# A change to a kernel

A Trainium2 kernel in raw Bass. Each change is traced through the code before it is run; then its result is given, and at the end why.

## The inputs

From the reference program:

~~~python
kernel_name = 'mk_seq_preln_d1_jaxref_r8_c5e590'
~~~

The reference program's inputs, by name, type and shape:

~~~text
L0_attn_x: float32 [8, 256, 256]
L0_attn_wq: float32 [256, 16, 128]
L0_attn_wk: float32 [256, 16, 128]
L0_attn_wv: float32 [256, 16, 128]
L0_attn_wo: float32 [16, 128, 256]
L0_ffn_gate_w: float32 [8, 256]
L0_ffn_w1: float32 [8, 256, 176]
L0_ffn_w3: float32 [8, 256, 176]
L0_ffn_w2: float32 [8, 176, 256]
L0_ffn_sw1: float32 [256, 352]
L0_ffn_sw3: float32 [256, 352]
L0_ffn_sw2: float32 [352, 256]
~~~

## The kernel

This version passes the check below. Parts that the changes do not touch are left out, as marked.

~~~python
from contextlib import ExitStack
import itertools
import numpy as np
import concourse.bass as bass
from concourse import mybir
# ... lines 6 to 11 stand in the diff
P = 128
B, S, D = 8, 256, 256
N, H = 16, 128
DC = D // P
ST = S // P
G, GH = 4, 4
GW = GH * H
NT = B * ST
E, I = 8, 176
SI = 2 * I
UW = 2 * I
# ... lines 23 to 26 left out
NSTAGE = 5
CH = 512
# ... lines 29 to 31 left out
GE = 3 * DC * GW
# ... lines 33 to 36 left out
TOP = 2
PAIRS = TOP * B * S
# ... lines 39 to 44 stand in the diff
NL = NJ - NF
NM = max(NF, NL)
TURN, GATE, RANK = 3, 4, 9
BY_POOL = 12
XSLOTS = 4
ESLOTS, NEAR = 12, 4
# ... lines 51 to 53 left out
RW = D + 1
DCONST = E * E + 16 + 2 * NM + E
def build(nc, x, wq, wk, wv, wo, gate_w, w1, w3, w2, sw1, sw3, sw2, cos_t, sin_t, mask_t, ident_t,
          order_t, base_t, own_t, route_t, plan_t, zero_t, out):
    ctx = ExitStack()
    with ctx:
        def sb(name, shape, dt=F32):
            return ctx.enter_context(nc.sbuf_tensor(name, shape, dt))
        def sem(name):
            return ctx.enter_context(nc.semaphore(name))
        resid = sb("resid", [P, NT, D])
# ... lines 65 to 71 stand in the diff
        v_late = [sb(f"v_late{a}", [P, GW]) for a in range(2)]
        cosn = sb("cosn", [P, S])
# ... lines 74 to 80 left out
        mv = sb("mv", [P, ST, 2])
        vare = sb("vare", [P, ST])
        rstd = sb("rstd", [P, ST])
        mhalf = sb("mhalf", [P, ST])
# ... lines 85 to 91 stand in the diff
        route = sb("route", [P, 2 * E * E + TOP * E])
        base = sb("base", [P, E])
        pair = sb("pair", [P, 2, ST * E])
        rank = sb("rank", [P, ST * E])
        pick = sb("pick", [P, TOP, ST * E])
        member = sb("member", [P, ST * E], F32R)
        prod = sb("prod", [P, 2, TOP, ST * E])
        red = sb("red", [P, 2, TOP, ST])
        slot = sb("slot", [P, TOP, ST], I32)
        own = sb("own", [P, ST])
        gaps = sb("gaps", [P, NT])
# ... lines 103 to 120 left out
        ups_s = [whl[0][:, b * US:(b + 1) * US].rearrange("p (u c m) -> p u c m", u=2, c=DC) for b in range(2)]
        d0 = 2 * US
        DE = 4 * D
        downs_e = whl[0][:, d0:d0 + E * DE].rearrange("p (e k m) -> p e k m", e=E, k=2)
        UE = 2 * DC * UW
        ups_e = [whl[1][:, 0:E * UE].rearrange("p (e b c m) -> p b e c m", e=E, b=2, c=DC)[:, b] for b in range(2)]
        ends = (d0 + E * DE, E * UE)
        downs_s = [whl[b][:, ends[b]:ends[b] + SB * D].rearrange("p (n d) -> p n d", n=SB) for b in range(2)]
        assert max(ends) + SB * D <= G * GE
        back = [whl[1][:, t * TOP * D:(t + 1) * TOP * D].bitcast(F32) for t in range(NT)]
# ... lines 131 to 142 stand in the diff
                   for t in (stage_all[:, rows_at:rows_at + DC * P], cosn[:, :], sinn[:, :], whl[1][:, G * GE - DC * P:G * GE].bitcast(F32))]
        assert max(ends) + SB * D <= G * GE - DC * P
        xs_t = [t[:, :].rearrange("p (a c s) -> p a c s", a=2, c=DC) for t in xnt_all]
# ... lines 146 to 160 stand in the diff
        first_tiles = work[:, 1024 - 2 * NF:1024].bitcast(I32).rearrange("p (a j) -> p a j", a=2)
        late_tiles = mask[:, D - 2 * NL:D].bitcast(I32).rearrange("p (a j) -> p a j", a=2)
# ... lines 163 to 168 stand in the diff
        bank = [ctx.enter_context(nc.psum_tensor(f"bank{a}", [P, 512], F32)) for a in range(8)]
        def cut(a, inner):
            return bank[a][:, :].rearrange("p (a b) -> p a b", b=inner)
        p_qk = [cut(0, S), cut(1, S)]
        p_v = bank[2]
        p_s = [cut(3, S), cut(4, S)]
        p_t = cut(5, P)
        p_o = cut(6, S)
        p_y = cut(7, D)
        p_turn = [cut(a, P) for a in (3, 4, 7)]
# ... lines 179 to 181 left out
        def p_us(t, u):
            return bank[((0, 1), (2, 3), (4, 5), (0, 1))[t][u] if t < S1 else 1 - u]
# ... lines 184 to 190 stand in the diff
        ident_in = sem("ident_in")
        tables_in = sem("tables_in")
# ... lines 193 to 197 left out
        staged = [sem(f"staged{a}") for a in range(NSTAGE)]
# ... lines 199 to 201 left out
        kept = [sem(f"kept{a}") for a in range(2)]
# ... lines 203 to 237 left out
        y_ps = sem("y_ps")
# ... lines 239 to 242 left out
        xn2_done = sem("xn2_done")
# ... lines 244 to 250 left out
        rank_done = sem("rank_done")
        pick_done = sem("pick_done")
# ... lines 253 to 259 stand in the diff
        scattered = sem("scattered")
        planned = sem("planned")
# ... lines 262 to 273 left out
        as_ps = sem("as_ps")
        as_hi = sem("as_hi")
# ... lines 276 to 283 stand in the diff
        sil_e_done = sem("sil_e_done")
        acts_e_done = sem("acts_e_done")
# ... lines 286 to 291 left out
        came = [sem(f"came{a}") for a in range(NT)]
# ... lines 293 to 303 left out
        def wait_pieces(eng, n):
            for who in range(2):
                wait(eng, w_lo[who], lo_count(n, who))
# ... lines 307 to 342 left out
        NATT = len(pieces)
# ... lines 344 to 372 left out
        NP = len(pieces)
        def kept_count(k):
            return sum(16 * len(kept_at[m]) for m in range(k % 2, k + 1, 2))
# ... lines 376 to 383 left out
        FIRST, LAST = 0, B - 1
# ... lines 385 to 395 left out
        def wait(eng, s, value):
            if not isinstance(value, int) or value > 0:
                eng.wait_ge(s, value)
        def rope_sum(eng, h):
            a = h % 2
            eng.tensor_tensor(roped[:, a], rope_cos[:, a], rope_sin[:, a], ALU.add).then_inc(rope_add, 1)
        block = ctx.enter_context(nc.Block())
        @block.sync
        def _(sp):
            x_t = x.rearrange("b (t p) d -> p (b t) d", p=P)
            sp.dma_start(resid[:, 0:ST, :], x_t[:, 0:ST, :]).then_inc(x_in, 16)
            sp.dma_start(ident[:, :], ident_t).then_inc(ident_in, 16)
# ... lines 408 to 414 left out
            def clear(k, half):
                wait(sp, cleared, 16 * len(cleared_parts))
                rows, some = slice(k * S, min((k + 1) * S, REGION)), slice(half * E // 2, (half + 1) * E // 2)
                here = xs_d[0:E * REGION, :].rearrange("(e r) d -> e r d", e=E)[some, rows, :]
                zero = zero_t[0:E * S, :].rearrange("(e r) d -> e r d", e=E)[some]
                sp.dma_start(here, zero[:, 0:rows.stop - rows.start, :]).then_inc(cleared, 16)
# ... lines 421 to 427 left out
            for n in range(NATT):
# ... lines 429 to 434 left out
                if n == 13:
# ... lines 436 to 438 left out
                    sp.dma_start(own[:, :], own_t).then_inc(own_in, 16)
# ... lines 440 to 443 left out
                if n in X_AFTER:
                    b = 1 + X_AFTER.index(n)
                    sp.dma_start(resid[:, b * ST:(b + 1) * ST, :], x_t[:, b * ST:(b + 1) * ST, :]).then_inc(
# ... lines 447 to 450 left out
            def keep(k):
                sp.wait_ge(w_lo[1], lo_count(NATT + k + 1, 1))
                for part, there in kept_at[k]:
                    sp.dma_start(there, part).then_inc(kept[k % 2], 16)
# ... lines 455 to 465 left out
            assert not parts_left
            sp.wait_ge(cleared, 16 * len(cleared_parts))
            sp.dma_start(xs_d[E * REGION:XROWS, :], zero_t[E * S:, :]).then_inc(cleared, 16)
            CLEARED = 16 * (len(cleared_parts) + 1)
            def free(g):
                sp.wait_ge(qk_ps, LAST * N + (g + 1) * GH)
                sp.wait_ge(v_ps, LAST * 2 * G + 2 * (g + 1))
            def part_in(a, lo, hi, done):
                sp.dma_start(whl[a][:, lo:hi].bitcast(F32), w_d[a, :, lo:hi]).then_inc(done, 16)
            sp.wait_ge(blank, 48)
# ... lines 476 to 489 stand in the diff
                    sp.wait_ge(xt_stored, 16 * LAST)
                    sp.dma_start(plan_at[0][:, 0:DCONST], plan_t).then_inc(first_plan_in, 16)
                free(g)
                if g == G - 1:
# ... lines 494 to 510 left out
            sp.wait_ge(scattered, 64 * SEQS)
# ... lines 512 to 520 left out
            sp.wait_ge(scattered, 64 * B)
# ... lines 522 to 530 left out
            for n in range(YSLOTS):
                sp.wait_ge(y_out[n], 16 * len(range(n, NJ, YSLOTS)))
# ... lines 533 to 537 left out
            for t in range(NT):
# ... lines 539 to 542 left out
                sp.dma_start(out_t[:, t:t + 1, :], resid[:, t:t + 1, :]).then_inc(stored, 16)
            sp.wait_ge(stored, 16 * NT)
        @block.tensor
        def _(pe):
            def three(out, lhs, rhs, start, stop, more=False):
                for n, (a, b) in enumerate(((1, 0), (0, 0), (0, 1))):
                    mm = pe.matmul(out, lhs[a], rhs[b], start=start and n == 0, stop=stop and n == 2,
                                   skip_group_check=more)
                return mm
            def transpose_xn(b):
                pe.wait_ge(xn_done, b + 1)
                for c in range(DC):
                    for t in range(ST):
                        mm = pe.transpose(p_qk[0][:, c, t * P:(t + 1) * P],
                                          xn[:, t, c * P:(c + 1) * P], ident[:, :])
                mm.then_inc(xnt_ps, 1)
            def project(h, first=False):
                for m in range(2):
                    for c in range(DC):
# ... lines 562 to 565 left out
                        mm = three(p_qk[h % 2][:, m, :], w, [xnt[b][:, c] for b in range(2)],
                                   c == 0, c == DC - 1)
                mm.then_inc(qk_ps, 1)
            def values(unit, c, into=p_v):
                g, t = unit // 2, unit % 2
                mm = three(into[:, :], [xnt[b][:, c, t * P:(t + 1) * P] for b in range(2)],
# ... lines 572 to 574 left out
            def scores(j):
# ... lines 576 to 581 left out
                if j < WHOLE:
                    mm = pe.matmul(p_s[a][:, 1, :], roped[:, a, 0, P:2 * P], roped[:, a, 1, :], start=True, stop=True)
                else:
                    mm = three(p_s[a][:, 1, :], [qkt[a][b][:, 0, P:2 * P] for b in range(2)],
                               [qkt[a][b][:, 1, :] for b in range(2)], True, True)
                mm.then_inc(s_ps, 1)
            def transpose_probs(h):
                for k in range(3):
                    mm = pe.transpose(p_t[:, k, :], prob[h % 2][:, k * P:(k + 1) * P], ident[:, :])
# ... lines 591 to 597 left out
            def output(h):
                for t in range(ST):
                    mm = three(p_y[:, t, :], [att[h % 2][b][:, t * P:(t + 1) * P] for b in range(2)],
# ... lines 601 to 697 left out
            def turn_rows(n, a):
                pe.wait_ge(xn2_done, n)
                for t in range(ST):
                    for c in range(DC):
                        mm = pe.transpose(p_turn[a][:, t * DC + c, :], xn2[:, t, c * P:(c + 1) * P], ident[:, :])
                mm.then_inc(xt2_ps, 1)
            def gate_scores(n, a):
                pe.wait_ge(xt2_cp, n)
                for t in range(ST):
                    for c in range(DC):
                        mm = pe.matmul(p_gate[a][:, t, :], xt2[:, t * DC + c, :], gate_t[:, c, :], start=c == 0,
                                       stop=c == DC - 1)
                mm.then_inc(gate_ps, 1)
# ... lines 711 to 718 left out
            def up_s(t, u):
                if u == 0:
# ... lines 721 to 724 left out
                    elif t == 1:
                        pe.wait_ge(v_hi, B * 2 * G)
# ... lines 727 to 730 left out
                    elif t == S1:
                        pe.wait_ge(acts_e_done, NJ - 1)
# ... lines 733 to 742 left out
                elif t == S1:
                    pe.wait_ge(acts_e_done, NJ)
                else:
                    pe.wait_ge(acts_s_done, t)
                for c in range(DC):
                    mm = three(p_us(t, u)[:, 0:UW], [xs_t[b][:, t % 2, c, :] for b in range(2)],
                               [ups_s[b][:, u, c, :] for b in range(2)], c == 0, c == DC - 1)
                mm.then_inc(us_ps, 1)
            def turn_s(t):
# ... lines 752 to 758 left out
                if t == S1:
                    pe.wait_ge(ae_lo, NJ)
                for k in range(SB):
                    r = min(P, SI - k * P)
                    mm = pe.transpose(p_as[t % 2][0:r, k, :], acts_s[:, t % 2, k * P:k * P + r], ident[:, :])
                mm.then_inc(as_ps, 1)
            def down_s(t):
# ... lines 766 to 771 left out
                if t == S1:
                    pe.wait_ge(ye_cp, NJ)
                elif t > 1:
                    pe.wait_ge(ys_add, t - 1)
                for k in range(SB):
                    r = min(P, SI - k * P)
# ... lines 778 to 790 stand in the diff
                    pe.wait_ge(sil_s_done, S1)
                if j == 1:
# ... lines 793 to 795 left out
                for c in range(DC):
                    mm = three(p_ue[j % 2][:, 0:UW], [xe_t[b][:, j % 2, c, :] for b in range(2)],
                               [ups_e[b][:, bass.ds(e, 1), c, :] for b in range(2)], c == 0, c == DC - 1)
                mm.then_inc(ue_ps, 1)
            def turn_e(j):
                pe.wait_ge(acts_e_done, j + 1)
                for k in range(2):
                    mm = pe.transpose(p_as[j % 2][:, k, :], acts_e[:, j % 2, k * P:(k + 1) * P], ident[:, :])
                mm.then_inc(ae_ps, 1)
            def down_e(j, e):
# ... lines 806 to 818 left out
                pe.matmul(y, both, downs_e[0:64 + E_TAIL, bass.ds(e, 1), 1, D:2 * D], start=False, stop=True).then_inc(ye_ps, 1)
# ... lines 820 to 830 left out
            for c, done in enumerate((first_ps, xnt_ps)):
                pe.transpose(p_qk[c][:, 0, P:2 * P], xn[:, 1, c * P:(c + 1) * P], ident[:, :]).then_inc(done, 1)
# ... lines 833 to 845 left out
            sequence(FIRST)
# ... lines 847 to 854 left out
            e = {}
# ... lines 856 to 870 stand in the diff
                    turn_s(3)
# ... lines 872 to 876 left out
                if j == GATE:
# ... lines 878 to 901 left out
        def _(dve):
# ... lines 903 to 908 left out
            def norm_stats(b):
                for t in range(ST):
                    op = nc.vector.bn_stats(stats[:, t, :], resid[:, b * ST + t, :])
                op.then_inc(stats_done, 1)
            def norm_mv(b):
                dve.wait_ge(stats_done, b + 1)
                for t in range(ST):
                    op = nc.vector.bn_aggr(mv[:, t, :], stats[:, t, :])
                op.then_inc(mv_done, 1)
# ... lines 918 to 924 stand in the diff
                op.then_inc(xn_done, 1)
            def rope_cosines(h):
                a = h % 2
                c = cosn[:, None, :].to_broadcast([P, 2, S])
                nc.vector.tensor_tensor(rope_cos[:, a], p_qk[a][:, :, :], c, ALU.mult)
# ... lines 930 to 936 left out
            def mask_and_max(h):
                a = h % 2
                for t, cols, keys, m in ((0, slice(0, P), slice(0, P), slice(P, 2 * P)),
                                         (1, slice(P, 3 * P), slice(0, S), slice(0, S))):
                    nc.vector.tensor_tensor_reduce(prob[a][:, cols], p_s[a][:, t, keys], mask[:, m], -SCALE, BIG,
                                                   ALU.add, ALU.min, bias[:, a, t:t + 1]).then_inc(max_done[t], 1)
# ... lines 943 to 1054 left out
            def residual(b):
                dve.wait_ge(y_ps, b * N + N)
                here = resid[:, bass.ds(b * ST, ST), :]
                nc.vector.tensor_tensor(here, here, p_y[:, :, :], ALU.add).then_inc(resid_done, 1)
            def rows_stats(n, b):
                dve.wait_ge(resid_done, n)
                for t in range(ST):
                    op = nc.vector.bn_stats(stats[:, t, :], resid[:, bass.ds(b * ST + t, 1), :])
                op.then_inc(stats2_done, 1)
            def rows_mv(n):
                dve.wait_ge(stats2_done, n)
                for t in range(ST):
                    op = nc.vector.bn_aggr(mv[:, t, :], stats[:, t, :])
# ... lines 1068 to 1079 stand in the diff
                                                 scores[:, t, :, None].to_broadcast([P, E, E]), ALU.is_gt)
                op.then_inc(above_done, 1)
            def rows_rank(n):
                dve.wait_ge(routed, (n - 1) * RP + 3)
                nc.vector.tensor_reduce(rank[:, :].rearrange("p (t e) -> p t e", t=ST), later, AX.X,
                                        ALU.add).then_inc(rank_done, 1)
                dve.wait_ge(rank_done, n)
                for t in range(ST):
                    mine = slice(t * E, (t + 1) * E)
                    op = nc.vector.tensor_tensor(pick[:, :, mine], rank[:, None, mine].to_broadcast([P, TOP, E]), wanted,
                                                 ALU.is_equal)
                op.then_inc(pick_done, 1)
            def places(n, a):
                dve.wait_ge(rank_ps, n)
                so_far = base[:, None, :].to_broadcast([P, ST, E])
                nc.vector.tensor_tensor(pair[:, 0, :].rearrange("p (t e) -> p t e", t=ST),
                                        p_rank[a].rearrange("p (t e) -> p t e", t=ST), so_far, ALU.add).then_inc(place_done, 1)
                dve.wait_ge(place_done, 2 * n - 1)
                nc.vector.tensor_tensor(base[:, :], base[:, :], p_total[a], ALU.add).then_inc(place_done, 1)
            def reduce_both(n):
                dve.wait_ge(routed, (n - 1) * RP + 5)
                nc.vector.tensor_reduce(red[:, :, :, :], prod[:, :, :, :].rearrange("p k c (t e) -> p (k c t) e", t=ST),
                                        AX.X, ALU.add).then_inc(red_done, 1)
# ... lines 1103 to 1105 left out
            def mult_s(t):
                dve.wait_ge(sil_s_done, t + 1)
                dve.wait_ge(us_ps, 2 * t + 2)
                nc.vector.tensor_tensor(acts_s[:, t % 2, :], acts_s[:, t % 2, :], p_us(t, 1)[:, 0:UW],
                                        ALU.mult).then_inc(acts_s_done, 1)
# ... lines 1111 to 1116 left out
            def add_s(t):
                dve.wait_ge(ys_ps, t + 1)
# ... lines 1119 to 1127 stand in the diff
                nc.vector.tensor_tensor(acts_e[:, j % 2, 0:I], acts_e[:, j % 2, 0:I], p_ue[j % 2][:, I:UW],
                                        ALU.mult).then_inc(acts_e_done, 1)
# ... lines 1130 to 1139 left out
            def plan_tiles(which, part):
# ... lines 1141 to 1193 left out
                if part == 6:
                    nc.vector.tensor_scalar(result[:, 0, :], tile_x, float(E - 1), 1.0, ALU.min, ALU.mult).then_inc(done, 1)
                    step(nc.vector.scalar_tensor_tensor(tile_a, tile_d, -float(P), tile_r, ALU.mult, ALU.add))
                    nc.vector.scalar_tensor_tensor(result[:, 1, :], tile_x, float(REGION), tile_a, ALU.mult,
                                                   ALU.add).then_inc(done, 1)
            def finish(t):
                dve.wait_ge(came[t], 16)
                nc.vector.scalar_tensor_tensor(resid[:, t, :], back[t][:, 0:D], wtop[:, 0, t:t + 1], resid[:, t, :],
                                               ALU.mult, ALU.add).then_inc(fin_last, 1)
                dve.wait_ge(fin_last, 2 * (t - BY_POOL) + 1)
                nc.vector.scalar_tensor_tensor(resid[:, t, :], back[t][:, D:], wtop[:, 1, t:t + 1], resid[:, t, :],
                                               ALU.mult, ALU.add).then_inc(fin_last, 1)
# ... lines 1206 to 1240 left out
            sequence(FIRST)
# ... lines 1242 to 1247 left out
            rows_mv(B)
            low_s(0)
# ... lines 1250 to 1263 stand in the diff
                    rows_low(S1 + (j - NJ + 4) // 2)
                if j > 0:
# ... lines 1266 to 1272 left out
                if j == GATE + 1:
# ... lines 1274 to 1282 left out
                if j == NF:
                    dve.wait_ge(th_done, 1)
                    nc.vector.tensor_scalar(wtop[:, 0, :], th, 0.5, 0.5, ALU.mult, ALU.add)
                    nc.vector.tensor_scalar(wtop[:, 1, :], th, -0.5, 0.5, ALU.mult, ALU.add).then_inc(wtop_done, 1)
# ... lines 1287 to 1303 left out
        def _(act):
            def split_hi(n):
                _, seen = pieces[n]
                if n == NATT:
                    wait_pieces(act, NATT)
                if n >= NATT + 2:
                    act.wait_ge(kept[n % 2], kept_count(n - NATT - 2))
# ... lines 1311 to 1314 left out
            def values_hi(unit, out=p_v):
                dst = (vbuf[unit // 2 % 2][0], v_late[unit // 2 % 2])[unit % 2]
                nc.scalar.copy(dst[:, :], out[:, :]).then_inc(v_hi, 1)
            def qkt_high(h):
                a = h % 2
                nc.scalar.copy(qkt[a][0][:, :, :], roped[:, a]).then_inc(qkt_hi, 1)
# ... lines 1321 to 1331 left out
            def xnt_high(b):
                act.wait_ge(xnt_ps, b + 1)
                nc.scalar.copy(xnt[0][:, :, :], p_qk[0][:, :, :]).then_inc(xnt_hi, 1)
            def sequence(b):
                j0 = b * N
                soon = int(b is LAST)
                for h in range(12 if b is LAST else N):
                    act.wait_ge(pt_ps, j0 + h + 1)
                    nc.scalar.copy(pt_late[:, :], p_t[:, 2, :])
                    nc.scalar.copy(pts[0][:, :, :], p_t[:, 0:2, :]).then_inc(pt_hi, 1)
# ... lines 1342 to 1357 left out
                    nc.scalar.copy(att[h % 2][0][:, :], p_o[:, h % 2, :]).then_inc(o_hi, 1)
                    if b is not FIRST:
                        if h + soon == 4:
# ... lines 1361 to 1366 stand in the diff
                        act.wait_ge(order_in, 16)
                        nc.scalar.copy(order[:, :, :], xt2[:, 0:2, :]).then_inc(order_set, 1)
            def closing():
                j0 = LAST * N
                def probs_high(h):
                    act.wait_ge(pt_ps, j0 + h + 1)
                    nc.scalar.copy(pt_late[:, :], p_t[:, 2, :])
                    nc.scalar.copy(pts[0][:, :, :], p_t[:, 0:2, :]).then_inc(pt_hi, 1)
# ... lines 1375 to 1377 left out
                def attended(h):
                    act.wait_ge(o_ps, j0 + h + 1)
                    nc.scalar.copy(att[h % 2][0][:, :], p_o[:, h % 2, :]).then_inc(o_hi, 1)
# ... lines 1381 to 1400 left out
            def rows_turned(n, a):
                act.wait_ge(xt2_ps, n)
                nc.scalar.copy(xt2[:, :, :], p_turn[a][:, :, :]).then_inc(xt2_cp, 1)
            def logits(n, a):
                act.wait_ge(gate_ps, n)
                nc.scalar.copy(pair[:, 1, :], p_gate[a].rearrange("p t e -> p (t e)")).then_inc(logit_done, 1)
            def rows_high(t):
                act.wait_ge(xs_in[t % XSLOTS], 16 * (t // XSLOTS + 1))
                if t == 0:
                    act.wait_ge(qk_ps, B * N)
                    act.wait_ge(v_ps, B * 2 * G)
                if t >= 2:
                    act.wait_ge(us_ps, 2 * t - 2)
                nc.scalar.copy(xs_t[0][:, t % 2], xs_slot[t % XSLOTS]).then_inc(xs_hi, 1)
# ... lines 1415 to 1419 left out
            def high_s(t):
# ... lines 1421 to 1423 left out
                for lo, hi, r in ((0, SB - 1, P), (SB - 1, SB, S_TAIL)):
# ... lines 1425 to 1432 stand in the diff
            def high_e(j):
                act.wait_ge(ae_ps, j + 1)
                nc.scalar.copy(act_e[0][:, j % 2], p_as[j % 2][:, 0:2, :]).then_inc(ae_hi, 1)
            def result(j):
                act.wait_ge(ye_ps, j + 1)
# ... lines 1438 to 1446 stand in the diff
                    act.wait_ge(fin_done, t - XSLOTS + 1)
                for c in range(TOP):
                    op = nc.scalar.activation(scaled[t % XSLOTS][:, c * D:(c + 1) * D], back[t][:, c * D:(c + 1) * D], ACT.Copy,
                                              scale=wtop[:, c, t:t + 1])
# ... lines 1451 to 1453 left out
            for c, (ready, done) in enumerate(((first_ps, first_hi), (xnt_ps, xnt_hi))):
                act.wait_ge(ready, 1)
                nc.scalar.copy(xnt[0][:, c, :], p_qk[c][:, 0, :]).then_inc(done, 1)
# ... lines 1457 to 1481 left out
            for j in range(NJ):
# ... lines 1483 to 1486 left out
                if j in (NJ - 4, NJ - 2):
                    rows_high(S1 + (j - NJ + 4) // 2)
# ... lines 1489 to 1495 left out
                    result(j - 2)
# ... lines 1497 to 1503 stand in the diff
            act.wait_ge(plan_done, 2)
            high_e(NJ - 1)
            silu_s(S1)
            result(NJ - 2)
            result(NJ - 1)
            for t in range(S1 + 1, NT):
                if t + 1 < NT:
# ... lines 1511 to 1520 left out
        def _(pool):
            def rsqrt(ready_sem, step_sem, done_sem, count, n):
                pool.wait_ge(ready_sem, count)
                nc.gpsimd.tensor_scalar(vare[:, 0:n], mv[:, 0:n, 1], EPS, 1.0, ALU.add, ALU.mult).then_inc(step_sem, 1)
# ... lines 1525 to 1530 left out
            def sequence(b):
                j0 = b * N
                soon = int(b is LAST)
                for h in range(13 if b is LAST else N):
# ... lines 1535 to 1538 left out
                    if b is FIRST and h == 0:
                        split_lo(10)
                        split_lo(11)
                    if b is not FIRST:
# ... lines 1543 to 1545 left out
                            first_place(b)
                        if h + soon == 11:
# ... lines 1548 to 1565 stand in the diff
                            store_turned(b, b - 1)
                        if h + soon == 7:
                            later_first(b)
                        if h + soon == 8:
                            sooner_first(b)
# ... lines 1571 to 1593 stand in the diff
                            split_lo(n)
                for n in split_now(b, N - 1):
# ... lines 1596 to 1618 left out
            def choose(n):
                pool.wait_ge(pick_done, n)
                nc.gpsimd.tensor_tensor(member[:, :], pick[:, 0, :], pick[:, 1, :], ALU.add).then_inc(routed, 1)
            def weigh(n):
                pool.wait_ge(place_done, 2 * n - 1)
                nc.gpsimd.tensor_tensor(prod[:, :, :, :], pick[:, None, :, :].to_broadcast([P, 2, TOP, ST * E]),
                                        pair[:, :, None, :].to_broadcast([P, 2, TOP, ST * E]), ALU.mult).then_inc(routed, 1)
            def address(n, b):
                pool.wait_ge(red_done, n)
                pool.wait_ge(cleared, 32 * n)
                nc.gpsimd.tensor_copy(slot[:, :, :], red[:, 0]).then_inc(routed, 1)
                nc.gpsimd.tensor_tensor(gaps[:, bass.ds(b * ST, ST)], red[:, 1, 0, :], red[:, 1, 1, :],
# ... lines 1631 to 1640 stand in the diff
                nc.gpsimd.tensor_scalar(own[:, :], own[:, :], float(TOP * S), 1.0, ALU.add, ALU.mult).then_inc(own_done, 1)
            def send(row, c, t):
                nc.gpsimd.indirect_dma_start(
                    out=xs_d, out_offset=bass.IndirectOffsetOnAxis(ap=slot[:, c, t:t + 1], axis=0),
                    in_=row, in_offset=None).then_inc(scattered, 16)
# ... lines 1646 to 1652 stand in the diff
            split_lo(4)
            pool.wait_ge(rope_mul, 1)
# ... lines 1655 to 1664 left out
            sequence(FIRST)
            pool.wait_ge(route_in, 64)
# ... lines 1667 to 1677 stand in the diff
                results_out(j, j + 1)
            later_first(B)
            sooner_first(B)
# ... lines 1681 to 1697 stand in the diff
                results_out(j, min(j + 1 + TOP * ST, NJ))
            for t in range(BY_POOL):
                pool.wait_ge(scaled_done, t + 1)
                pool.wait_ge(ys_add, t + 1)
                nc.gpsimd.tensor_tensor(resid[:, t, :], resid[:, t, :], scaled[t % XSLOTS][:, 0:D], ALU.add).then_inc(fin_first, 1)
                pool.wait_ge(fin_first, t + 1)
                nc.gpsimd.tensor_tensor(resid[:, t, :], resid[:, t, :], scaled[t % XSLOTS][:, D:], ALU.add).then_inc(fin_done, 1)
def shape_constants():
# ... lines 1706 to 1709 left out
    row, col = np.arange(P)[:, None], np.arange(P)[None, :]
# ... lines 1711 to 1743 left out
~~~

## The check

Each version is built for the chip and then run in the instruction-level simulator with its race detector on. The run must end, and the outputs must be finite and agree with the reference within bounds. A version can fail by a data race, a semaphore race, a deadlock, NaN or inf, wrong values, a read of memory that it has not written, or a refusal by the build. The simulator fills memory that was never written with NaN and refuses most reads of bytes that still belong to an earlier tile.

## Change 1, to the kernel above

~~~diff
--- before.py
+++ after.py
@@ -6,6 +6,7 @@
 F32 = mybir.dt.float32
 F32R = mybir.dt.float32r
 I32 = mybir.dt.int32
+U16 = mybir.dt.uint16
 ALU = mybir.AluOpType
 ACT = mybir.ActivationFunctionType
 AX = mybir.AxisListType
@@ -39,6 +40,7 @@
 NJ = (PAIRS - E) // P + E
 REGION = B * S + P
 XROWS = E * REGION + E * P
+HSLOTS = 6
 S1 = 4
 SEQS = 7
 NF = (TOP * SEQS * S - E * (P - 1) + P - 1) // P
@@ -65,7 +67,7 @@
         stage = sb("stage", [P, NSTAGE, CH])
         whl = [sb(f"w_{b}", [P, G * GE + N * D], F32R) for b in ("hi", "lo")]
         ident = sb("ident", [P, P])
-        xn = sb("xn", [P, ST, D])
+        xn = sb("xn", [P, ST, RW])
         xnt_all = [sb(f"xnt_{b}", [P, DC * S], F32R) for b in ("hi", "lo")]
         work = sb("work", [P, 2816])
         vbuf = [[sb(f"v_{b}{a}", [P, GW], F32R) for b in ("hi", "lo")] for a in range(2)]
@@ -85,7 +87,7 @@
         bias = sb("bias", [P, 2, ST])
         rsum = sb("rsum", [P, 2, ST])
         rinv = sb("rinv", [P, 2, ST])
-        xn2 = sb("xn2", [P, ST, RW])
+        xn2 = sb("xn2", [P, ST, D])
         xt2 = sb("xt2", [P, ST * DC, P])
         gate_t = sb("gate_t", [P, DC, E])
         order = sb("order", [P, 2, P], F32R)
@@ -131,12 +133,12 @@
         assert NT * TOP * D <= E * UE
         above, later, sooner = (xn[:, :, :].rearrange("p t d -> p (t d)")[:, a * ST * E * E:(a + 1) * ST * E * E].rearrange(
             "p (t i j) -> p t i j", t=ST, i=E) for a in range(3))
-        th = xn[:, 1, D // 2:D // 2 + NT]
-        wtop = xn[:, 1, D // 2 + NT:D // 2 + 3 * NT].rearrange("p (c t) -> p c t", c=TOP)
+        th = work[:, 784:784 + NT]
+        wtop = work[:, 800:800 + TOP * NT].rearrange("p (c t) -> p c t", c=TOP)
         before, behind = (route[:, a * E * E:(a + 1) * E * E].rearrange("p (i j) -> p i j", i=E) for a in range(2))
         wanted = route[:, 2 * E * E:].rearrange("p (c e) -> p c e", c=TOP)
         stage_all = stage[:, :, :].rearrange("p a b -> p (a b)")
-        results_at = NEAR * RW
+        results_at = NEAR * D
         rows_at = results_at + (YSLOTS - 4) * D
         assert rows_at + DC * P <= NSTAGE * CH
         xs_slot = [t.rearrange("p (c s) -> p c s", c=DC)
@@ -146,15 +148,20 @@
         acts_s = work[:, 1024:1024 + 2 * SI].rearrange("p (a m) -> p a m", a=2)
         act_s = [[t[:, 0:SB * P].rearrange("p (k m) -> p k m", k=SB) for t in two] for two in vbuf]
         acts_e = work[:, 2048:2048 + 4 * P].rearrange("p (a m) -> p a m", a=2)
-        far = G * GE
-        assert (ESLOTS - NEAR) * RW <= N * D
-        x_slot = [stage_all[:, n * RW:(n + 1) * RW] for n in range(NEAR)]
-        x_slot += [whl[1][:, far + n * RW:far + (n + 1) * RW].bitcast(F32) for n in range(ESLOTS - NEAR)]
+        x_slot = [stage_all[:, n * D:(n + 1) * D] for n in range(NEAR)]
+        x_slot += [stage_all[:, rows_at + DC * P:rows_at + DC * P + D], work[:, 0:D]]
+        assert len(x_slot) == HSLOTS and rows_at + DC * P + D <= NSTAGE * CH
+        x_halves = [t.bitcast(U16).rearrange("p (k s) -> p k s", k=2 * DC) for t in x_slot]
+        x_place = [work[:, 840 + n:841 + n] for n in range(ESLOTS)]
+        x_words = [work[:, 2560:2816], work[:, 1728:1984]]
         y_slot = [v_late[n // 2][:, n % 2 * D:(n % 2 + 1) * D] for n in range(4)]
         y_slot += [stage_all[:, results_at + n * D:results_at + (n + 1) * D] for n in range(YSLOTS - 4)]
         scaled = [stage_all[:, n * TOP * D:(n + 1) * TOP * D] for n in range(XSLOTS)]
         assert XSLOTS * TOP * D <= rows_at
         twin = work[:, DC * P:DC * P + ST * RW].rearrange("p (t d) -> p t d", t=ST)
+        late_rows = stage_all[:, 0:ST * RW].rearrange("p (t d) -> p t d", t=ST)
+        def sent_rows(n):
+            return late_rows if n == B - 1 else xn
         xe_t = [t[:, :, :].rearrange("p a (c s) -> p a c s", c=DC) for t in qkt[0]]
         act_e = [t[:, :, :].rearrange("p a (k s) -> p a k s", k=2) for t in qkt[1]]
         plan_at = (xt2[:, :, :].rearrange("p k s -> p (k s)"), mask[:, :])
@@ -163,6 +170,7 @@
         assert DCONST <= D - 2 * NL
         plan_room = (xn[:, :, :].rearrange("p t d -> p (t d)"), work[:, 1024:1728])
         xs_d = nc.dram_tensor("rows_by_expert", (XROWS, RW), F32, kind="Internal").ap()
+        xs_halves = xs_d.bitcast(U16)
         res_d = nc.dram_tensor("results_by_token", (PAIRS + E * (S + P), D), F32, kind="Internal").ap()
         w_d = nc.dram_tensor("weights_split", (2, P, G * GE), F32, kind="Internal").ap()
         xt_d = nc.dram_tensor("rows_transposed", (B, P, ST * D), F32, kind="Internal").ap()
@@ -184,7 +192,6 @@
         p_ue = [bank[0], bank[1]]
         p_as = [cut(2, P), cut(3, P)]
         p_yy = [bank[4], bank[5]]
-        p_xe = cut(6, P)
         x_in = sem("x_in")
         x1_in = sem("x1_in")
         x_rest_in = sem("x_rest_in")
@@ -253,7 +260,7 @@
         rank_ps = sem("rank_ps")
         own_in = sem("own_in")
         own_done = sem("own_done")
-        twin_done = sem("twin_done")
+        halves_done = sem("halves_done")
         place_done = sem("place_done")
         red_done = sem("red_done")
         cleared = sem("cleared")
@@ -276,8 +283,8 @@
         as_lo = sem("as_lo")
         ys_ps = sem("ys_ps")
         ys_add = sem("ys_add")
-        x_got = [sem(f"x_got{a}") for a in range(ESLOTS)]
-        xe_ps = sem("xe_ps")
+        x_got = [sem(f"x_got{a}") for a in range(HSLOTS)]
+        x_merged = sem("x_merged")
         xe_hi = sem("xe_hi")
         xe_lo = sem("xe_lo")
         ue_ps = sem("ue_ps")
@@ -476,14 +483,16 @@
             for a in range(2):
                 sp.wait_ge(kept[a], kept_count(NK - 2 + (NK + a) % 2))
             def tile_in(j):
-                if j == NEAR:
-                    sp.wait_ge(y_ps, B * N)
+                if j >= HSLOTS:
+                    sp.wait_ge(x_merged, j - HSLOTS + 1)
                 if j >= ESLOTS:
                     sp.wait_ge(y_out[(j - ESLOTS) % YSLOTS], 16 * ((j - ESLOTS) // YSLOTS + 1))
                 at = first_tiles[0:1, 1, j:j + 1] if j < NF else late_tiles[0:1, 1, j - NF:j - NF + 1]
                 row = nc.values_load(at, engines=(mybir.EngineType.SP,), min_val=0,
                                      max_val=XROWS - P, skip_runtime_bounds_check_because="a tile of the list")
-                sp.dma_start(x_slot[j % ESLOTS], xs_d[bass.ds(row, P), :]).then_inc(x_got[j % ESLOTS], 16)
+                sp.dma_start_transpose(x_halves[j % HSLOTS], xs_halves[bass.ds(row, P), 0:2 * D]).then_inc(x_got[j % HSLOTS], 16)
+                with nc.allow_non_contiguous_dma(reason="a word of each row"):
+                    sp.dma_start(x_place[j % ESLOTS], xs_d[bass.ds(row, P), D:RW]).then_inc(x_got[j % HSLOTS], 16)
             for g in range(G):
                 if g == 2:
                     sp.wait_ge(gate_ps, LAST)
@@ -778,13 +787,6 @@
                     mm = three(p_yy[t % 2][:, 0:D], [act_s[t % 2][b][0:r, k, :] for b in range(2)],
                                [downs_s[b][0:r, k, :] for b in range(2)], k == 0, k == SB - 1)
                 mm.then_inc(ys_ps, 1)
-            def turn_x(j):
-                if j >= 1:
-                    pe.wait_ge(xe_lo, j)
-                pe.wait_ge(x_got[j % ESLOTS], 16 * (j // ESLOTS + 1))
-                for c in range(DC):
-                    mm = pe.transpose(p_xe[:, c, :], x_slot[j % ESLOTS][:, c * P:(c + 1) * P], ident[:, :])
-                mm.then_inc(xe_ps, 1)
             def up_e(j, e):
                 pe.wait_ge(xe_lo, j + 1)
                 if j == 0:
@@ -856,15 +858,12 @@
             for j in range(2):
                 e[j] = tile_expert(j)
             up_s(3, 1)
-            turn_x(0)
             down_s(0)
             turn_s(2)
             pe.wait_ge(experts_in, 16 * (2 * G - 1))
             up_e(0, e[0])
             down_s(1)
             for j in range(NJ):
-                if j + 1 < NJ:
-                    turn_x(j + 1)
                 if j > 0:
                     up_e(j, e[j])
                 if j == 0:
@@ -918,7 +917,7 @@
             def norm_x(b):
                 dve.wait_ge(rstd_done, b + 1)
                 for t in range(ST):
-                    op = nc.vector.tensor_scalar(xn[:, t, :], resid[:, b * ST + t, :], mv[:, t, 0:1],
+                    op = nc.vector.tensor_scalar(xn[:, t, 0:D], resid[:, b * ST + t, :], mv[:, t, 0:1],
                                                  rstd[:, t:t + 1], ALU.subtract, ALU.mult)
                     if b is FIRST and t == 0:
                         op.then_inc(first_xn, 1)
@@ -1068,12 +1067,15 @@
                 op.then_inc(mv2_done, 1)
             def rows_norm(n, b):
                 dve.wait_ge(rstd2_done, n)
+                wait(dve, halves_done, n - 1)
                 for t in range(ST):
                     op = nc.vector.tensor_scalar(xn2[:, t:t + 1, 0:D], resid[:, bass.ds(b * ST + t, 1), :], mv[:, t, 0:1],
                                                  rstd[:, t:t + 1], ALU.subtract, ALU.mult)
                 op.then_inc(xn2_done, 1)
             def compare(n):
                 dve.wait_ge(logit_done, n)
+                if n < B:
+                    wait(dve, scattered, 64 * (n - 1))
                 scores = pair[:, 1, :].rearrange("p (t e) -> p t e", t=ST)
                 for t in range(ST):
                     op = nc.vector.tensor_tensor(above[:, t], scores[:, t, None, :].to_broadcast([P, E, E]),
@@ -1119,9 +1121,13 @@
                 if t >= BY_POOL:
                     dve.wait_ge(fin_last, 2 * (t - BY_POOL) + 2)
                 nc.vector.tensor_tensor(resid[:, t, :], resid[:, t, :], p_yy[t % 2][:, 0:D], ALU.add).then_inc(ys_add, 1)
+            def merge_x(j):
+                dve.wait_ge(x_got[j % HSLOTS], 32 * (j // HSLOTS + 1))
+                nc.vector.tensor_copy(x_words[j % 2].bitcast(U16).rearrange("p (s two) -> p two s", two=2),
+                                      x_halves[j % HSLOTS].rearrange("p (two c) s -> p two (c s)", two=2)).then_inc(x_merged, 1)
             def low_x(j):
                 dve.wait_ge(xe_hi, j + 1)
-                nc.vector.tensor_tensor(xe_t[1][:, j % 2], p_xe[:, 0:DC, :], xe_t[0][:, j % 2],
+                nc.vector.tensor_tensor(xe_t[1][:, j % 2], x_words[j % 2].rearrange("p (c s) -> p c s", c=DC), xe_t[0][:, j % 2],
                                         ALU.subtract).then_inc(xe_lo, 1)
             def mult_e(j):
                 dve.wait_ge(sil_e_done, j + 1)
@@ -1250,14 +1256,18 @@
             mult_s(2)
             low_s(1)
             mult_s(3)
+            merge_x(0)
             low_x(0)
             low_s(2)
+            merge_x(1)
             add_s(0)
             mult_e(0)
             add_s(1)
             for j in range(NJ):
                 if j + 1 < NJ:
                     low_x(j + 1)
+                if j + 2 < NJ:
+                    merge_x(j + 2)
                 if j == 0:
                     low_s(3)
                 if j in (NJ - 4, NJ - 2):
@@ -1361,6 +1371,12 @@
                             rows_turned(b, soon)
                         if h + soon == 5:
                             logits(b, soon)
+                    if b is LAST and h == 8:
+                        for a in range(2):
+                            act.wait_ge(kept[a], kept_count(NP - NATT - 2 + (NP - NATT + a) % 2))
+                        halves(b, sent_rows(b))
+                    if b is not FIRST and b is not LAST and h == 11:
+                        halves(b, sent_rows(b))
                     for n in split_now(b, h):
                         split_hi(n)
                     if b is FIRST and h == 9:
@@ -1425,8 +1441,10 @@
                     op = nc.scalar.copy(act_s[t % 2][0][0:r, lo:hi, :], p_as[t % 2][0:r, lo:hi, :])
                 op.then_inc(as_hi, 1)
             def high_x(j):
-                act.wait_ge(xe_ps, j + 1)
-                nc.scalar.copy(xe_t[0][:, j % 2], p_xe[:, 0:DC, :]).then_inc(xe_hi, 1)
+                act.wait_ge(x_merged, j + 1)
+                if j >= 2:
+                    act.wait_ge(ue_ps, j - 1)
+                nc.scalar.copy(xe_t[0][:, j % 2], x_words[j % 2].rearrange("p (c s) -> p c s", c=DC)).then_inc(xe_hi, 1)
             def silu_e(j):
                 act.wait_ge(ue_ps, j + 1)
                 nc.scalar.activation(acts_e[:, j % 2, 0:I], p_ue[j % 2][:, 0:I], ACT.Silu).then_inc(sil_e_done, 1)
@@ -1438,9 +1456,10 @@
                 if j >= YSLOTS:
                     act.wait_ge(y_out[j % YSLOTS], 16 * (j // YSLOTS))
                 nc.scalar.copy(y_slot[j % YSLOTS], p_yy[j % 2][:, 0:D]).then_inc(ye_cp, 1)
-            def copy_rows():
-                act.wait_ge(xn2_done, B)
-                nc.scalar.copy(twin[:, :, 0:D], xn2[:, :, 0:D]).then_inc(twin_done, 1)
+            def halves(n, rows):
+                act.wait_ge(xn2_done, n)
+                nc.scalar.copy(rows[:, :, 0:D].bitcast(U16).rearrange("p t (two d) -> p t two d", two=2),
+                               xn2[:, :, :].bitcast(U16).rearrange("p t (d two) -> p t two d", two=2)).then_inc(halves_done, 1)
             def scale(t):
                 act.wait_ge(came[t], 16)
                 if t >= XSLOTS:
@@ -1497,7 +1516,10 @@
                 if j == GATE:
                     logits(B, 2)
                 if j == TURN + 2:
-                    copy_rows()
+                    halves(B, twin)
+                if j == GATE + 4:
+                    act.wait_ge(pick_done, B)
+                    halves(B, xn)
                 if j == RANK + 6:
                     act.wait_ge(routed, B * RP)
                     nc.scalar.activation(th, gaps[:, :], ACT.Tanh, scale=0.5).then_inc(th_done, 1)
@@ -1548,18 +1570,16 @@
                             weigh(b)
                         if h + soon == 12:
                             address(b, b - 1)
-                        if h == 14:
+                        if h == 15:
                             second_place(b)
-                        if h == 15:
-                            next_own(b)
                     if (b is not LAST or h + 3 < N) and j0 + h + 3 >= WHOLE:
                         pool.wait_ge(qkt_hi, j0 + h + 4 - WHOLE)
                         low((h + 3) % N)
                     if h == 6 and b is not LAST:
                         rsqrt(mv_done, vare_done, rstd_done, b + 2, ST)
                     if b is not FIRST:
-                        if h == 1:
-                            wait(pool, scattered, 64 * (b - 1))
+                        if h == 0 and b > 1:
+                            send(sent_rows(b - 1)[:, 1, :], 1, 1)
                         if h == 2:
                             rsqrt(mv2_done, vare2_done, rstd2_done, b, ST)
                         if h + soon == 5:
@@ -1571,23 +1591,23 @@
                         if h + soon == 12:
                             pool.wait_ge(own_done, 3 * b - 2)
                             pool.wait_ge(routed, b * RP - 1)
-                            send(xn2[:, 0, :], 0, 0)
+                            pool.wait_ge(halves_done, b)
+                            send(sent_rows(b)[:, 0, :], 0, 0)
                         if b is LAST and h == 11:
-                            send(xn2[:, 1, :], 0, 1)
+                            send(sent_rows(b)[:, 1, :], 0, 1)
                         if b is LAST and h == 12:
                             second_place(b)
                             pool.wait_ge(own_done, 3 * b - 1)
-                            send(xn2[:, 0, :], 1, 0)
-                            send(xn2[:, 1, :], 1, 1)
+                            send(sent_rows(b)[:, 0, :], 1, 0)
+                            send(sent_rows(b)[:, 1, :], 1, 1)
                             next_own(b)
                             pool.wait_ge(xt_stored, 16 * b)
                         if b is not LAST and h == 13:
-                            send(xn2[:, 1, :], 0, 1)
-                        if h == 14:
+                            send(sent_rows(b)[:, 1, :], 0, 1)
+                        if h == 15:
                             pool.wait_ge(own_done, 3 * b - 1)
-                            send(xn2[:, 0, :], 1, 0)
-                        if h == 15:
-                            send(xn2[:, 1, :], 1, 1)
+                            send(sent_rows(b)[:, 0, :], 1, 0)
+                            next_own(b)
                             pool.wait_ge(xt_stored, 16 * b)
                     for n in split_now(b, h - 1):
                         if lo_by(n) == 1:
@@ -1631,10 +1651,12 @@
                                         ALU.subtract).then_inc(routed, 1)
             def first_place(n):
                 wait(pool, own_done, 3 * (n - 1))
-                nc.gpsimd.tensor_copy(xn2[:, :, D].bitcast(I32), own[:, :]).then_inc(own_done, 1)
+                if n == LAST:
+                    pool.wait_ge(halves_done, n)
+                nc.gpsimd.tensor_copy(sent_rows(n)[:, :, D].bitcast(I32), own[:, :]).then_inc(own_done, 1)
             def second_place(n):
                 pool.wait_ge(scattered, 64 * n - 32)
-                nc.gpsimd.tensor_scalar(xn2[:, :, D].bitcast(I32), own[:, :], 1.0, 1.0, ALU.add,
+                nc.gpsimd.tensor_scalar(sent_rows(n)[:, :, D].bitcast(I32), own[:, :], 1.0, 1.0, ALU.add,
                                         ALU.mult).then_inc(own_done, 1)
             def next_own(n):
                 pool.wait_ge(own_done, 3 * n - 1)
@@ -1646,7 +1668,7 @@
             def results_out(j, tiles):
                 pool.wait_ge(ye_cp, tiles)
                 nc.gpsimd.indirect_dma_start(
-                    out=res_d, out_offset=bass.IndirectOffsetOnAxis(ap=x_slot[j % ESLOTS][:, D:RW].bitcast(I32), axis=0),
+                    out=res_d, out_offset=bass.IndirectOffsetOnAxis(ap=x_place[j % ESLOTS].bitcast(I32), axis=0),
                     in_=y_slot[j % YSLOTS], in_offset=None).then_inc(y_out[j % YSLOTS], 16)
             rsqrt(mv_done, vare_done, rstd_done, 1, ST)
             split_lo(1)
@@ -1667,11 +1689,7 @@
             pool.wait_ge(own_in, 16)
             for b in range(1, B):
                 sequence(b)
-            pool.wait_ge(scattered, 64 * (B - 1))
             rsqrt(mv2_done, vare2_done, rstd2_done, B, ST)
-            for c, rows in enumerate((xn2, twin)):
-                op = nc.gpsimd.tensor_scalar(rows[:, :, D].bitcast(I32), own[:, :], float(c), 1.0, ALU.add, ALU.mult)
-            op.then_inc(own_done, 1)
             results_out(0, 1)
             store_turned(B, LAST)
             for j in range(1, 4):
@@ -1681,17 +1699,20 @@
             for j in range(4, 6):
                 results_out(j, j + 1)
             choose(B)
+            for c, rows in enumerate((xn, twin)):
+                op = nc.gpsimd.tensor_scalar(rows[:, :, D].bitcast(I32), own[:, :], float(c), 1.0, ALU.add, ALU.mult)
+            op.then_inc(own_done, 1)
             for j in range(6, 8):
                 results_out(j, j + 1)
             weigh(B)
             results_out(8, 9)
             address(B, LAST)
-            pool.wait_ge(twin_done, 1)
+            pool.wait_ge(halves_done, B + 1)
             pool.wait_ge(own_done, 3 * B - 2)
             pool.wait_ge(routed, B * RP - 1)
             for n in range(TOP * ST):
                 pool.wait_ge(ye_cp, 10 + n)
-                send((xn2, twin)[n // ST][:, n % ST, :], n // ST, n % ST)
+                send((xn, twin)[n // ST][:, n % ST, :], n // ST, n % ST)
             for j in range(9, NJ):
                 if j + TOP * ST >= NJ:
                     pool.wait_ge(us_ps, 2 * S1 + 1 + j + TOP * ST - NJ)
~~~

### Trace

1. Inventory in diff order.
 - `U16` and `HSLOTS = 6` are added. `xn` widens to RW=257 and `xn2` narrows to 256.
 - `th` and `wtop` move to `work[784:832]`. `results_at` becomes 1024. `x_slot` now has six entries (stage 0:1024, one at `rows_at+256`, `work[0:256]`). `x_halves`, `x_place`, `x_words`, `late_rows` and `sent_rows` are new.
 - `xs_halves` is new and `p_xe` (bank 6) is removed. Semaphores: `twin_done` becomes `halves_done`, `xe_ps` becomes `x_merged`, and `x_got` drops to 6.
 - `tile_in` loses the `y_ps` wait, waits on `x_merged`, and issues a transposing DMA plus a one-word DMA.
 - PE loses `turn_x`. DVE gains `merge_x`, a `halves_done` wait and a `scattered` wait. ACT gains `halves`.
 - Pool sends from `sent_rows`, its schedule shifts, and two `scattered` waits go.

2. Layout of `work` (2816 words). `twin` is 256:770, `th` 784:800, `wtop` 800:832, `x_place` 840:852. NF=(3584-1016+127)//128=21, so `first_tiles` is 982:1024. `acts_s` and `plan_room[1]` are 1024:1728, `x_words[1]` 1728:1984, `acts_e` 2048:2560, `x_words[0]` 2560:2816. All new ranges are disjoint. In stage, `XSLOTS * TOP * D <= rows_at` gives 2048 ≤ rows_at, and `rows_at + DC * P + D <= NSTAGE * CH` gives rows_at ≤ 2048. The printed assertions leave 2048, consistent with YSLOTS=8, and slot 4 is 2304:2560.

3. Is the data order right? `halves` writes u16 low halves 0:256 and high halves 256:512 of each row. The DMA transpose gives `x_halves[p, k, s] = row s, column k*128+p`, so k=0,1 are low halves of channel blocks 0,1 and k=2,3 high. `merge_x` reads `(two c) s -> two (c s)` and writes `(s two)`. Word c*128+s gets its own low and high half. u16 through fp32 is exact below 2^24, as the Trainium skill's VectorE page states. The values return bit for bit.

4. Is the transpose legal? It is issued from SP, 2-byte, into SBUF, 128 rows, with slot starts at multiples of 1024 bytes within their tensors. The Trainium skill's DMA page asks for HWDGE, a 2-byte dtype, a partition multiple of 16 and 32-byte alignment. All are met as far as tensor bases are aligned. One issuing stream transposes, and the scatters do not, so the crossbar corruption case does not arise. Source pitch is 1028 bytes; the Trainium skill does not state a rule against it.

5. Semaphores of a tile. Each j adds 16+16 to `x_got[j % 6]`, and `merge_x(j)` waits `32 * (j // 6 + 1)`: j=0 gives 32, j=6 gives 64, j=38 gives 224. j=6 is issued only after `x_merged >= 1`, so slot 0 has one pair in flight and only the full count passes. `x_place[j % 12]` is rewritten at j≥12 after `y_out` of j-12, whose scatter reads it.

6. Double buffers. Loop j runs `low_x(j+1)` then `merge_x(j+2)`. `merge_x(2)` rewrites `x_words[0]`; its readers are `high_x(0)`, whose `xe_hi` was waited by `low_x(0)`, and `low_x(0)` itself, covered by the later `x_merged` of `merge_x(1)`, which `high_x(1)` waits for and whose `xe_hi` `low_x(1)` waits for. `high_x(2)` rewrites `xe_t[0][0]`, read by `up_e(0)`; `ue_ps >= 1` closes that. `low_x` inherits it through `xe_hi`. The PE order lost with `turn_x` is therefore replaced.

7. Does dropping `y_ps` in `tile_in` expose slots? The old far slots lay over `whl[1]`, and none do now. Tiles come after `scattered, 64 * SEQS` = 448 and the first plan, so attention's use of the low part of `work` should be over. `x_words` is first written after the DVE residual of LAST, which waits `y_ps`.

8. `xn` as send buffer for n=1..6. `compare(n)` waits 64*(n-1) before rewriting it, covering the late send at the next h=0. That send uses `sent_rows(b - 1)`, and b=7 still sends `xn`. Does `compare(8)` need the wait? n=7 sends from `late_rows`, and `compare(7)` already waited 384.

9. Does `halves(b, xn)` at h==11 overwrite `xn` before PE transposes the next sequence's norm? It waits only `xn2_done` itself. Pool's `low((h + 3) % N)` needs the next sequence's head 0 roped by h=13, so the transpose falls near h=10 or 11. The exact ACT line of `xnt_high(b+1)` is left out, so this remains open, though nothing printed contradicts it.

10. The own column: `xn[:, 0, 256]` is flat word 256, the first word of `sooner` (256:384). For n=B the write is after `choose(B)`, when `sooner` is dead. For b<B the h of `first_place` is left out; it stands just above the h+soon==11 branch, and must follow `sooner_first` at 8. No printed line decides it.

11. LAST: `halves` at h==8 waits both `kept` totals before writing stage 0:514, and `first_place(7)` waits `halves_done` 7. `x_slot[0]` loads after `scattered` reaches 448. The removed Pool wait of 448 before `address(B)` is carried by `results_out(0)`: `ye_cp` follows a tile loaded after that wait.

12. Counts. `halves_done` reaches 7 by LAST, then 8 at j=5 and 9 at j=8; Pool waits B+1=9. `own_done` goes to 21, then 22 = 3*B-2. `second_place` waits 64n-32 after two sends of n, and the fourth send follows it. These agree.

13. Deadlock? ACT at j=8 waits `pick_done` B. `later_first(B)` and `sooner_first(B)` follow `results_out(3)`, and choice precedes `results_out(6)`, so picking belongs before RANK=9. DVE blocks for tile 21 at j=19, where the old `low_x(21)` blocked at j=20; tile 21 needs `y_out` of tile 9, with `ye_cp` 14. The late plan's exact DVE trips are left out, but it must already have preceded j=20. Tile j=12 needs result 0, so SP was already paced by consumption.

14. `halves(B, xn)` waits `pick_done`, so comparison data is dead. `th` and `wtop` have left `xn`, so the sends from `xn` meet no weight.

15. Forecast: every traced printed ordering closes. The riskiest new access is `halves(b, xn)` at h==11 beside the next norm and transpose, supported by the head-0 lookahead but not by a printed wait. `compare`'s `scattered` wait closes its other side. A pass is expected, with a data race the main alternative.

Verdict before the run: it passes the check (chance of passing: 71 in 100).

### Result

The version produced NaN or inf.

~~~text
NonfiniteError: xn has 54 nan elements, 0.16415369649805447%
~~~

## Trying a fix

The percentage gives the view: 54 / 0.0016415 is 32896 = 128 * 257, so one row block of `xn`, as `send` reads it through `in_=row`. `halves` now packs each row's 256 low halves into its first 128 words. Such a word is two mantissa halves, and its fp32 exponent is all ones about once in 256: 128 * 128 / 256 = 64 expected, near the 54 found. These are valid bits, not unwritten memory, but `send` still types source and destination as fp32. Step 3 checked only the merged values. The repair can carry packed rows under an integer type of the same width. `send` is the one place that covers `xn`, `late_rows` and `twin`; printed later reads of the halves already use `U16`, and column `D` holds small integers.

~~~diff
--- before.py
+++ after.py
@@ -1664,6 +1664,6 @@
             def send(row, c, t):
                 nc.gpsimd.indirect_dma_start(
-                    out=xs_d, out_offset=bass.IndirectOffsetOnAxis(ap=slot[:, c, t:t + 1], axis=0),
-                    in_=row, in_offset=None).then_inc(scattered, 16)
+                    out=xs_d.bitcast(I32), out_offset=bass.IndirectOffsetOnAxis(ap=slot[:, c, t:t + 1], axis=0),
+                    in_=row.bitcast(I32), in_offset=None).then_inc(scattered, 16)
             def results_out(j, tiles):
                 pool.wait_ge(ye_cp, tiles)
~~~

Both sides become `I32`, so the scatter is a copy without a cast, with the same 257 words and row offsets, and no word is judged as a float. No count, wait or space total changes. The remaining risk is a fault that the early stop hid: the left-out lines around `halves` at h == 11, the later reuse of `xn`, or the order of `x_place`. A pass is more likely than not. Chance of passing: 75 in 100.

The patched version passed the check.

The run confirms that the integer view of the scatter lets this version pass, race detector included; it was not run on a chip. It does not show which send met the check first. The patch moves the same bytes in the same order as before, so it quiets the check without altering the program's data. It gives up no overlap and no part of the change.

## Why change 1 failed

The rule that decides the case is the check's own: NaN or inf is a failure, and the simulator applies it to the source of a pure copy under the dtype of its view. By the Trainium skill's DMA page a copy is a memcpy, and a cast arises where the source and destination dtypes differ or the destination is float32r; both were F32. So a chip should carry the bits through (not run). Before the change `send` read plain `xn2` values, finite as F32, with a small integer in column `D`.

The trace in hindsight. Step 3 went wrong by omission. Its "The values return bit for bit" is right for the ends of the path, but it did not ask under which dtype each carrier reads the packed words between them. `xn` and `xs_d` are F32 and `send` passed `in_=row` with no bitcast, while `halves`, the transposing DMA and `merge_x` reach the halves through `U16`. Reading the exponent bits of one word made of two low halves would have shown it.

The data race that step 15 named as the main alternative is not borne out: the patched version keeps the `halves` calls and `compare`'s wait and passes with the race detector on.

To carry over. When a change packs 16-bit halves of floats into an F32 buffer, check the dtype under which each later instruction, plain DMAs included, reads those words: this simulator refuses NaN patterns even in a pure copy.
